# Graph neural network with dense aggregation layers and windowed edge attention

A Trainium2 kernel in raw Bass, and a series of changes to it. Each change is traced through the code, then its result is given.

SP loads the edge arrays, features and weights; DVE packs each edge into a six-field bf16 record in `tab`. SP stores `tab` to `flat` and rereads it as overlapping windows of 128 records, 16 records apart, into `etab`. For each 128-node tile Pool gathers one `etab` row per four-destination panel, `nswb` rounds per tile, while PE transposes the fields, ScalarE copies them out of PSUM, DVE forms one-hot matrices, and PE accumulates adjacency counts and aggregates in PSUM. A later loop over sweeps and turns of edge groups computes attention with a running maximum over windows of 48 destinations. Named semaphores order the engines against each other, and `link` makes DVE wait for its own instruction through `s_dve`.

## The inputs

The reference program's inputs, by name, type and shape:

~~~text
x: float32 [3125, 256]
src: int32 [53125]
dst: int32 [53125]
edge_weight: float32 [53125]
L0_gnn_W: float32 [256, 256]
L0_gnn_b: float32 [256]
L1_gnn_W_rel: float32 [256, 256]
L1_gnn_b_rel: float32 [256]
L1_gnn_W_root: float32 [256, 256]
L2_gnn_W: float32 [4, 256, 64]
L2_gnn_att: float32 [4, 128]
L3_gnn_W: float32 [256, 256]
L3_gnn_b: float32 [256]
~~~

## The kernel

This version passes the check below. Parts that the changes do not touch are left out, as marked.

~~~python
from contextlib import ExitStack
import numpy as np
import concourse.bass as bass
from concourse import mybir
ALU = mybir.AluOpType
ACT = mybir.ActivationFunctionType
AX_X = mybir.AxisListType.X
F32 = mybir.dt.float32
BF16 = mybir.dt.bfloat16
I32 = mybir.dt.int32
I16 = mybir.dt.int16
P = 128
WIN = 48
KC = 5
SLOTS = 5
BIG = 1e30
EPS = 1e-5
SLOPE = 0.01
NEG = -1000.0
PAN = 4
NPAN = P // PAN
HALF = NPAN // 2
QUAD = 4
QUADS = NPAN // QUAD
HQ = QUADS // 2
GRAN = 16
COLS = 416
FIELDS = 6
LO, CODE, W1, PID = 0, 1, 2, 5
DLO, DHI = 64, 50
DB = COLS // HALF
NOWHERE = 4095
def gnn_program(nc, x, src, dst, edge_weight, w0, b0, w_rel, b_rel, w_root, w_att, att, w3, b3, out):
    N, D = x.shape
    E = src.shape[0]
    H, _, F = w_att.shape
    EP = max(p for p in range(1, P + 1) if E % (p * KC * SLOTS) == 0)
    GROUPS = E // (EP * KC)
    TURNS = GROUPS // SLOTS
    NT = -(-N // P)
    NPAD = NT * P
    LAST = N - (NT - 1) * P
    ROWS = -(-E // GRAN)
    DEAD = ROWS
    TAIL = E - (P - 1) * COLS
    CGRP = COLS // GRAN
    MOST = -(-ROWS // (P // GRAN)) + 1
    assert TURNS > 2 and SLOTS % 2 and NPAD - N >= WIN and D == 2 * P
    assert 0 < TAIL <= COLS - GRAN and DEAD * GRAN + P <= P * COLS + GRAN and N < NOWHERE and NT * PAN <= 128 and DLO * DHI >= N and DB * HALF == COLS
    FH = F + 1
    PARTS = 3
    ZG = H * FH + H + H * PARTS // 2
    ES, ED = H * FH, H * FH + H
    HW = H * WIN
    SWEEPS = -(-N // WIN)
    AT = NT * P
    ctx = ExitStack()
    with ctx:
        def sb(name, shape, dt=F32):
            return ctx.enter_context(nc.sbuf_tensor(name, shape, dt))
        def sem(name):
            return ctx.enter_context(nc.semaphore(name))
        flat = nc.dram_tensor("edge_list", (P * COLS + GRAN, FIELDS), BF16, kind="Internal").ap()
        etab = nc.dram_tensor("edge_rows", (ROWS + 1, P * FIELDS), BF16, kind="Internal").ap()
        atab = nc.dram_tensor("adjacency", (NT, P, AT), F32, kind="Internal").ap()
        ztab = nc.dram_tensor("attention_rows", (NPAD, ZG), F32, kind="Internal").ap()
        iota_w = sb("iota_w", [P, WIN])
        ident = sb("ident", [P, P])
        ident16 = sb("ident16", [P, P], BF16)
        ones = sb("ones", [P, P])
        upper = sb("upper", [NPAN, NPAN])
        steps = sb("steps", [P, SWEEPS])
        wide = sb("wide", [P, SWEEPS])
        dstf = sb("dstf", [EP, GROUPS, KC])
        gmin = sb("gmin", [EP, GROUPS])
        gmax = sb("gmax", [EP, GROUPS])
        cmin = sb("cmin", [GROUPS, 1])
        cmax = sb("cmax", [GROUPS, 1])
        cspan = sb("cspan", [GROUPS, 1])
        dgmin = sb("dgmin", [GROUPS, 2, GROUPS])
        bmin = sb("bmin", [P, GROUPS])
        base_f = sb("base_f", [P, GROUPS])
        base_i = sb("base_i", [P, GROUPS], I32)
        span = sb("span", [P, 1])
# ... lines 85 to 201 left out
        banks = [ctx.enter_context(nc.psum_tensor(f"bank{i}", [P, 512], F32)) for i in range(8)]
# ... lines 203 to 245 left out
        def three(s):
            return 2 if s == SLOTS - 1 else s % 2
        def has(k, first, last):
            return not (first and k < 0 or last and k >= SLOTS)
        def tile_cols(t):
            return bass.ds(t * P, P)
        block = ctx.enter_context(nc.Block())
        @block.sync
        def _(sp):
            sp.wait_ge(s_pad, 1)
            def edges(a, d, extra, loaded):
                whole = bass.AP(d.tensor, d.offset, [[COLS, P - 1], [1, COLS + extra]])
                sp.dma_start(a[0:112, 0:COLS + extra], whole[0:112, :]).then_inc(loaded, 16)
                sp.dma_start(a[112:P - 1, 0:COLS + extra], whole[112:P - 1, :]).then_inc(loaded, 16)
                sp.dma_start(a[P - 1:P, 0:TAIL], d[(P - 1) * COLS:E].rearrange("(a e) -> a e", a=1)).then_inc(loaded, 16)
            edges(dst_e, dst, 1, ld_dst)
            edges(src_e, src, 0, ld_src)
            edges(w_e, edge_weight, 0, ld_ew)
            sp.dma_start(x_sb[:, 0:NT - 1, :], x[0:(NT - 1) * P, :].rearrange("(t p) f -> p t f", p=P)).then_inc(ld_x, 16)
            sp.dma_start(x_sb[0:LAST, NT - 1, :], x[(NT - 1) * P:N, :]).then_inc(ld_x, 16)
            sp.dma_start(w0_sb[:], w0.rearrange("(k p) o -> p k o", p=P)).then_inc(ld_wts, 16)
            sp.dma_start(w3_sb[:], w3.rearrange("(k p) o -> p k o", p=P)).then_inc(ld_wts, 16)
            sp.dma_start(wrel_r[:], w_rel.rearrange("(k p) i -> p k i", p=P)).then_inc(ld_wts, 16)
            sp.dma_start(wroot_r[:], w_root.rearrange("(k p) i -> p k i", p=P)).then_inc(ld_wts, 16)
            for k in range(2):
                sp.dma_start(watt_r[:, k, :].rearrange("p (h f) -> p h f", h=H),
                             w_att[:, k * P:(k + 1) * P, :].rearrange("h p f -> p h f")).then_inc(ld_wts, 16)
            sp.dma_start(att_b[:], att.partition_broadcast(P)).then_inc(ld_wts, 16)
            for j, b in enumerate((b0, b_rel, b3)):
                sp.dma_start(bias[:, j, :], b.partition_broadcast(P)).then_inc(ld_wts, 16)
            sp.dma_start(dst_i[:], dst.rearrange("(g p k) -> p g k", p=EP, k=KC)).then_inc(ld_dsti, 16)
            sp.wait_ge(s_tab, 6)
            sp.dma_start(flat[0:P * COLS, :].rearrange("(p e) f -> p e f", p=P), tab[:]).then_inc(s_flat, 16)
            sp.dma_start(flat[P * COLS:P * COLS + GRAN, :].rearrange("(a e) f -> a e f", a=1),
                         tab[P - 1:P, COLS - GRAN:COLS, :]).then_inc(s_flat, 16)
            sp.wait_ge(s_flat, 32)
            sp.dma_start(etab[:, :], bass.AP(flat.tensor, 0, [[GRAN * FIELDS, ROWS + 1], [1, P * FIELDS]])).then_inc(s_etab, 16)
            sp.wait_ge(s_nswb, 1)
            nswb = sp.value_load(nswb_i[0:1, 0:1], min_val=1, max_val=MOST)
            for t in range(NT):
                sp.wait_ge(c_wad, nswb * (QUADS * (t + 1)) + QUADS)
                sp.sem_inc(held, 1)
                sp.dma_start(atab[t], aw[t % 2].rearrange("p b d -> p (b d)")).then_inc(a_stored[t % 2], 16)
            def load_a(slot, t, loaded):
                sp.dma_start(slot.rearrange("p b d -> p (b d)"), atab[t]).then_inc(loaded, 16)
            for t in range(NT):
                s = t % 4
                if t == 0:
                    sp.wait_ge(s_wz, 1)
                    sp.wait_ge(s_wTc, 2)
                    sp.wait_ge(b_h, NT)
                    sp.wait_ge(a_stored[0], 16 * (NT - NT // 2))
                    sp.wait_ge(a_stored[1], 16 * (NT // 2))
                elif t == 2:
                    sp.wait_ge(c_oh, nswb * (2 * NT) + 2)
                    sp.sem_inc(held, 1)
                elif t >= 4:
                    sp.wait_ge(e1["dense"], t - 3)
# ... lines 304 to 343 left out
            for q in range(NT - 4, NT):
                n = P if q < NT - 1 else LAST
                sp.wait_ge(e3["xn"], q + 1)
                sp.dma_start(out[q * P:q * P + n, :], xnT[0:n, q % 2].rearrange("p k n -> p (k n)")).then_inc(
# ... lines 348 to 351 left out
        def _(pool):
            G = nc.gpsimd
            G.iota(ident[:], [[1, P]], base=0, channel_multiplier=-1, allow_small_or_imprecise_dtypes=True)
            G.iota(iota4, [[1, P], [0, QUAD]], base=0, channel_multiplier=0,
                   allow_small_or_imprecise_dtypes=True)
            G.iota(iota_w[:], [[1, WIN]], base=0, channel_multiplier=0, allow_small_or_imprecise_dtypes=True)
            G.iota(panel[:], [[NPAN, NT]], base=0, channel_multiplier=1, allow_small_or_imprecise_dtypes=True)
            G.iota(steps[:], [[WIN, SWEEPS]], base=WIN, channel_multiplier=0,
                   allow_small_or_imprecise_dtypes=True).then_inc(s_const, 1)
            pool.wait_ge(s_nswb, 1)
            nswb = pool.value_load(nswb_i[0:1, 0:1], min_val=1, max_val=MOST)
            pool.wait_ge(s_cur, 1)
            pool.wait_ge(s_etab, 16)
            pool.sem_inc(c_T, 1)
            pool.sem_inc(c_next, 1)
            def edge_rows(t, i):
                pool.wait_ge(c_T, i + 1)
                pool.wait_ge(c_next, i + 1)
                pool.sem_inc(held, 1)
                G.indirect_dma_start(out=raw.rearrange("p e f -> p (e f)"), out_offset=None, in_=etab[:, :],
                                     in_offset=bass.IndirectOffsetOnAxis(ap=cur[:, t:t + 1], axis=0)).then_inc(c_gath, 16)
                pool.wait_ge(c_gath, i * 16 + 16)
                pool.sem_inc(held, 1)
                G.tensor_scalar(cur[:, t:t + 1], cur[:, t:t + 1], float(P // GRAN), float(DEAD), ALU.add,
                                ALU.min).then_inc(c_next, 1)
                G.tensor_scalar(off, raw[:, :, PID].bitcast(I16), panel[:, t:t + 1], 256.0, ALU.is_equal,
                                ALU.mult).then_inc(c_off, 1)
                pool.wait_ge(c_off, i + 1)
                G.tensor_tensor(raw[:, :, CODE], raw[:, :, CODE], off, ALU.add).then_inc(c_raw, 1)
            for t in range(NT):
                if t >= 2:
                    pool.wait_ge(a_stored[t % 2], 16 * (t // 2))
                G.memset(aw[t % 2], 0.0).then_inc(c_zero, 1)
                with pool.Fori(0, nswb) as r:
                    edge_rows(t, nswb * t + r)
            edge_rows(NT - 1, nswb * NT)
            pool.wait_ge(c_dense, nswb * NT)
            pool.sem_inc(held, 1)
            G.memset(big1[:, 0:2 * NPAD], 0.0)
            G.memset(big1[:, 2 * NPAD:], 0.0).then_inc(acc_clear, 1)
            pool.wait_ge(e1["dense"], NT)
            pool.wait_ge(acc_clear, 1)
            G.memset(big2[:, 0:2 * NPAD], -BIG)
            G.memset(big2[:, 2 * NPAD:], -BIG).then_inc(cleared, 1)
            pool.wait_ge(z_stored[0], 16 * (NT - NT // 2))
            pool.wait_ge(z_stored[1], 16 * (NT // 2))
            pool.wait_ge(s_sweeps, 1)
            nsw = pool.value_load(nsw_i[0:1, 0:1], min_val=1, max_val=SWEEPS)
            with pool.Fori(0, nsw) as r:
                with pool.Fori(0, TURNS) as q:
                    for s in range(SLOTS):
                        pool.wait_ge(idx_ready[s], 16 * (r * TURNS + q + 1))
                        pool.sem_inc(held, 1)
                        for c in range(KC):
                            G.indirect_dma_start(
# ... lines 407 to 410 left out
        def _(act):
            S = nc.scalar
# ... lines 413 to 417 left out
            def scaled(t):
                act.wait_ge(b_h, t + 1)
                act.wait_ge(s_dinv, 1)
                if t >= 2:
                    act.wait_ge(b_p3, t - 1)
                h = out_banks[t % 2][:, 0:D]
                S.activation(u2[:, t % 2, :], h, ACT.Copy, scale=dinv[:, t:t + 1]).then_inc(b_y, 1)
                S.activation(y0p[:, t, 0, :], h, ACT.Copy, scale=dinv[:, t:t + 1]).then_inc(b_p1, 1)
            act.wait_ge(s_flat, 32)
            for t in range(NT + 1):
                if t < NT:
# ... lines 429 to 434 left out
            def digits(i, h, first=False):
                act.wait_ge(c_T, i + 2)
                if not first:
                    act.wait_ge(c_oh, i * 2 + (h - 1))
                S.copy(digs[h], digT[:, :, h * HALF:(h + 1) * HALF]).then_inc(c_dig, 1)
            def counts(i, q):
                act.wait_ge(c_quad, i * QUADS + (q + 1))
                S.copy(ac[:, :, q * QUAD * PAN:(q + 1) * QUAD * PAN],
                       cnt_banks[q % 2][:, 0:NT * QUAD * PAN].rearrange("p (b d) -> p b d", b=NT)).then_inc(c_cev, 1)
            def deviation(e, t):
                act.wait_ge(e["mv"], t + 1)
                S.activation(std[:, t % 2], mv[:, t % 2, 1:2], ACT.Sqrt, bias=epsc[:, :]).then_inc(e["std"], 1)
            def transposed(e, t, freed):
                act.wait_ge(e["T"], t + 1)
                if t >= 2:
                    act.wait_ge(freed, t - 1)
                S.copy(xnT[:, t % 2], xnT_bank.rearrange("p (k n) -> p k n", k=2)).then_inc(e["xnT"], 1)
            for h in range(2):
                digits(0, h, first=True)
            for t in range(NT + 2):
# ... lines 455 to 465 left out
                if t >= 2:
                    act.wait_ge(e0["rr"], t - 1)
                    S.copy(ybuf[:, t - 2, :], rr_bank[:, D:2 * D]).then_inc(e0["y"], 1)
                if 1 <= t <= NT:
                    transposed(e0, t - 1, e0["rr"])
# ... lines 471 to 489 left out
            def attention_turn(r, q, first=False, last=False):
                def copy_hots(k):
                    i = r * GROUPS + q * SLOTS + k
                    act.wait_ge(y["hotT_ps"], i + 1)
                    act.wait_ge(y["ed_ps"], i + SLOTS)
                    S.copy(hotT[:], hotT_bank[:, :, 0:EP]).then_inc(y["hotT_ready"], 1)
                def penalties(k):
                    s, i = k % SLOTS, r * GROUPS + q * SLOTS + k
                    act.wait_ge(y["hot_ready"], i + 1)
                    act.wait_ge(y["val_ready"], i + 1)
                    S.activation(pen[:, three(s)], hot16[:, s], ACT.Identity, bias=far[0:EP, :],
                                 scale=3 * BIG).then_inc(y["pen_ready"], 1)
                def exponentials(k):
                    s, i = k % SLOTS, r * GROUPS + q * SLOTS + k
                    act.wait_ge(y["dm_ready"], i + 1)
                    act.wait_ge(y["accmul"], i + 1)
                    S.activation(resc[:, three(s), :], dm[:, :], ACT.Exp).then_inc(y["resc_ready"], 1)
                    act.wait_ge(y["shifted"], i + 1)
                    act.wait_ge(y["slot_free"], i + SLOTS if s == 0 else i + SLOTS - 1)
                    S.activation(prob[:, s % 2, :, :], val[:, three(s), :, :], ACT.Exp).then_inc(y["prob_ready"], 1)
                if first:
# ... lines 511 to 524 left out
            def stage(t):
                if t >= SLOTS:
                    act.wait_ge(e2["y"], t - SLOTS + 1)
                S.copy(stg[0:FH, t % SLOTS], acc_h[0:FH, :, tile_cols(t)]).then_inc(e2["stg"], 1)
# ... lines 529 to 538 left out
                    act.wait_ge(e2["z"], t - 2)
                    S.copy(ybuf[:, t - 3, :], rr_bank[:, 0:D]).then_inc(e2["y3"], 1)
            for t in range(NT):
                deviation(e3, t)
        @block.vector
        def _(dve):
            n = [0]
            def link(ins):
                n[0] += 1
                ins.then_inc(s_dve, 1)
                dve.wait_ge(s_dve, n[0])
            V = nc.vector
            V.memset(x_sb[:, NT - 1, :], 0.0)
            V.memset(dst_e[96:P, :], NOWHERE)
            V.memset(src_e[96:P, :], 0)
            V.memset(w_e[96:P, :], 0.0).then_inc(s_pad, 1)
            V.memset(epsc[:], EPS)
            V.memset(far[:], -3 * BIG)
            V.memset(ones[:], 1.0)
            V.memset(wz[:], 0.0)
            dve.wait_ge(s_const, 1)
            link(V.tensor_scalar(upper[:], ident[0:NPAN, 0:NPAN], 0.0, None, ALU.is_gt))
            link(V.tensor_scalar(ident[:], ident[:], 0.0, None, ALU.is_equal))
            V.tensor_copy(ident16[:], ident[:])
            dve.wait_ge(ld_dst, 48)
            d = dst_e[:, 0:COLS]
            V.tensor_scalar(dlo_i, d, DLO - 1, None, ALU.bitwise_and)
            V.tensor_scalar(dhi_i, d, 6, None, ALU.logical_shift_right).then_inc(s_digits, 1)
            link(V.tensor_scalar(pid_i, d, 2, None, ALU.logical_shift_right))
            link(V.tensor_reduce(gq_i, pid_i.rearrange("p (g e) -> p g e", e=GRAN), AX_X, ALU.max))
            V.tensor_scalar(gqd_i[:, 0], gq_i, NPAN - 1, None, ALU.bitwise_and)
            link(V.tensor_scalar(gqd_i[:, 1], gq_i, 5, None, ALU.logical_shift_right))
            link(V.tensor_copy(gqd, gqd_i))
            V.tensor_tensor(gq_lo, iota_w[:, 0:NPAN].unsqueeze(1).to_broadcast([P, CGRP, NPAN]),
                            gqd[:, 0].unsqueeze(2).to_broadcast([P, CGRP, NPAN]), ALU.is_equal)
            V.tensor_tensor(gq_hi, iota_w[:, 0:NT].unsqueeze(1).to_broadcast([P, CGRP, NT]),
                            gqd[:, 1].unsqueeze(2).to_broadcast([P, CGRP, NT]), ALU.is_equal)
            link(V.tensor_tensor(later, dst_e[:, 1:COLS + 1], d, ALU.is_lt))
            V.tensor_reduce(disorder[:], later, AX_X, ALU.add).then_inc(s_gq, 1)
            V.tensor_copy(tab[:, :, PID].bitcast(I16), pid_i).then_inc(s_tab, 1)
            link(V.tensor_scalar(d_i, d, PAN - 1, None, ALU.bitwise_and))
            dve.wait_ge(ld_src, 48)
            V.tensor_scalar(lo_i, src_e, P - 1, None, ALU.bitwise_and)
            link(V.tensor_scalar(c_i, src_e, 5, 124, ALU.logical_shift_right, ALU.bitwise_and))
            V.tensor_copy(tab[:, :, LO], lo_i).then_inc(s_tab, 1)
            V.scalar_tensor_tensor(out=tab[:, :, CODE], in0=c_i, scalar=-256.0, in1=d_i, op0=ALU.add,
                                   op1=ALU.add).then_inc(s_tab, 1)
            dve.wait_ge(ld_ew, 48)
            rest = w_e
            for j in range(3):
                V.tensor_copy(tab[:, :, W1 + j], rest).then_inc(s_tab, 1)
                if j < 2:
                    dve.wait_ge(s_tab, 4 + j)
                    link(V.tensor_tensor(w_r[:, j], rest, tab[:, :, W1 + j], ALU.subtract))
                    rest = w_r[:, j]
            dve.wait_ge(s_dup, 1)
            def numbers(width):
                return iota4[:, 0:width].unsqueeze(1).to_broadcast([P, HQ, width, QUAD])
            def repeated(digit, width):
                return digit.rearrange("p (q c) -> p q c", q=HQ).unsqueeze(2).to_broadcast([P, HQ, width, QUAD])
            def digit_one_hots(b):
                j = b % 2
                if b >= 2:
                    dve.wait_ge(s_cnt, b - 1)
                sl = slice(b * HALF, (b + 1) * HALF)
                V.tensor_tensor(oh[j][0][:, :, 0:DLO], numbers(DLO), repeated(dlo[:, sl], DLO), ALU.is_equal)
                V.tensor_tensor(oh[j][1][:, :, 0:DHI], numbers(DHI), repeated(dhi[:, sl], DHI),
                                ALU.is_equal).then_inc(s_onehots, 1)
            for b in range(DB // 2):
                digit_one_hots(b)
            dve.wait_ge(s_hist, 1)
            V.tensor_scalar(sorted_[:], banks[5][:, NT:NT + 1], 0.0, None, ALU.is_equal)
            V.tensor_scalar(unsorted[:], banks[5][:, NT:NT + 1], 0.0, float(ROWS), ALU.is_gt, ALU.mult)
            link(V.tensor_copy(hist[:], banks[5][0:NPAN, 0:NT]))
            V.tensor_reduce(hmax[:], hist[:], AX_X, ALU.max).then_inc(s_histc, 1)
            for b in range(DB // 2, DB // 2 + 3):
                digit_one_hots(b)
            dve.wait_ge(s_colsum, 1)
            V.tensor_copy(colsum[:], banks[7][0:NT, 0:NPAN])
            V.tensor_reduce(most[:], banks[7][0:1, 2 * NPAN:3 * NPAN], AX_X, ALU.max).then_inc(s_colsumc, 1)
            dve.wait_ge(s_colsumc, 1)
            link(V.tensor_tensor(most[:], most[:], unsorted[0:1, :], ALU.max))
            link(V.tensor_copy(most_i[:], most[:]))
            link(V.tensor_scalar(most_i[:], most_i[:], 3, None, ALU.logical_shift_right))
            link(V.tensor_scalar(nswb_i[:], most_i[:], 1.0, None, ALU.add))
            V.tensor_copy(most[:], nswb_i[:]).then_inc(s_nswb, 1)
            for b in range(DB // 2 + 3, DB // 2 + 6):
                digit_one_hots(b)
            dve.wait_ge(s_first, 1)
            link(V.tensor_scalar(first_f[:], banks[7][0:NPAN, 4 * NPAN:4 * NPAN + NT], sorted_[0:NPAN, :], None, ALU.mult))
            V.tensor_scalar(cur[:], first_f[:], float(DEAD), None, ALU.min).then_inc(s_cur, 1)
            for b in range(DB // 2 + 6, DB):
                digit_one_hots(b)
            dve.wait_ge(ld_wts, 160)
            for k in range(2):
                V.tensor_copy(wz[:, k, 0:H * FH].rearrange("p (h f) -> p h f", h=H)[:, :, 0:F],
                              watt_r[:, k, :].rearrange("p (h f) -> p h f", h=H))
                for j, at_ in ((0, ES), (1, ED)):
                    tmp = u2[:, j, :].rearrange("p (h f) -> p h f", h=H)
                    link(V.tensor_tensor(tmp, watt_r[:, k, :].rearrange("p (h f) -> p h f", h=H),
                                         att_b[:, :, j * F:(j + 1) * F], ALU.mult))
                    link(V.tensor_reduce(wz[:, k, at_:at_ + H], tmp, AX_X, ALU.add))
            V.tensor_copy(unsorted[:], epsc[:]).then_inc(s_wz, 1)
            for m in range(2):
# ... lines 643 to 646 left out
            link(V.tensor_copy(dstf[:], dst_i[:]))
            V.tensor_reduce(gmin[:], dstf[:], AX_X, ALU.min)
            V.tensor_reduce(gmax[:], dstf[:], AX_X, ALU.max).then_inc(s_gm, 1)
            dve.wait_ge(s_gmT, 1)
            V.tensor_reduce(cmin[:], banks[6][0:GROUPS, 0:EP], AX_X, ALU.min)
            link(V.tensor_reduce(cmax[:], banks[6][0:GROUPS, EP:2 * EP], AX_X, ALU.max))
            link(V.tensor_tensor(cspan[:], cmax[:], cmin[:], ALU.subtract))
            V.tensor_scalar(dgmin[:, 0, :], ident[0:GROUPS, 0:GROUPS], cmin[:, 0:1], None, ALU.mult)
            V.tensor_scalar(dgmin[:, 1, :], ident[0:GROUPS, 0:GROUPS], cspan[:, 0:1], None, ALU.mult).then_inc(s_dg, 1)
            dve.wait_ge(s_bb, 1)
            V.tensor_copy(bmin[:], banks[7][:, 0:GROUPS])
# ... lines 658 to 662 left out
            V.tensor_copy(nsw_f[:], nsw_i[:]).then_inc(s_sweeps, 1)
            dve.wait_ge(s_cnt, DB)
            cnt = banks[0][0:DLO, 0:2 * NT].rearrange("p (t b) -> p b t", b=2)
            for b in range(2):
# ... lines 667 to 670 left out
            def xT_copy(t):
                dve.wait_ge(b_xT, t + 1)
                if t >= 2:
                    dve.wait_ge(b_h, t - 1)
                V.tensor_copy(xnT[:, t % 2].rearrange("p k n -> p (k n)"), banks[1 + 5 * (t % 2)][:, 0:D]).then_inc(b_xTc, 1)
# ... lines 676 to 689 left out
            def one_hot_lo(h):
                V.tensor_tensor(oh[h][0], numbers(P), repeated(digs[h][:, LO], P), ALU.is_equal)
            def one_hot_code(h):
                V.tensor_tensor(oh[h][1], numbers(NT * PAN), repeated(digs[h][:, CODE], NT * PAN), ALU.is_equal).then_inc(c_k, 1)
            def weighted(i, h, j):
                if j == 0:
                    dve.wait_ge(c_k, i * 2 + (h + 1))
                ins = V.tensor_tensor(oh[h][2][:, j], oh[h][1], repeated(digs[h][:, W1 + j], NT * PAN), ALU.mult)
                if j == 2:
                    ins.then_inc(c_oh, 1)
            def free_half(i, h, first=False):
                dve.wait_ge(c_dig, i * 2 + (h + 1))
                if not first:
                    dve.wait_ge(c_quad, i * QUADS + (QUADS // 2 * (h + 1) - QUADS))
            def add_weights(t, i, q):
                dve.wait_ge(c_quad, i * QUADS + (q + 1))
                dve.wait_ge(c_wad, i * QUADS + (q + 1))
                part = aw[t % 2][:, :, q * QUAD * PAN:(q + 1) * QUAD * PAN]
                V.tensor_tensor(part, part, w_banks[q % 2][:, 0:NT * QUAD * PAN].rearrange("p (b d) -> p b d", b=NT),
                                ALU.add).then_inc(c_wad, 1)
            def variance(e, t):
                link(V.bn_stats(stats[:, t % 2, :], u2[:, t % 2, :]))
                V.bn_aggr(mv[:, t % 2, :], stats[:, t % 2, :]).then_inc(e["mv"], 1)
            def normalise(e, t, to):
                dve.wait_ge(e["std"], t + 1)
                link(V.reciprocal(rstd[:, t % 2], std[:, t % 2]))
                V.tensor_scalar(to, u2[:, t % 2, :], mv[:, t % 2, 0:1], rstd[:, t % 2], ALU.subtract,
                                ALU.mult).then_inc(e["xn"], 1)
            def sums0(t):
                u = u2[:, t % 2, :]
                dve.wait_ge(c_dense, nswb * (t + 1))
                V.scalar_tensor_tensor(out=u, in0=out_banks[t % 2][:, 0:D], scalar=dinv[:, t:t + 1], in1=bias[:, 0, :],
                                       op0=ALU.mult, op1=ALU.add).then_inc(e0["u"], 1)
                dve.wait_ge(e0["u"], t + 1)
                link(V.scalar_tensor_tensor(out=u, in0=u, scalar=0.0, in1=x_sb[:, t, :], op0=ALU.max, op1=ALU.add))
                variance(e0, t)
            def residual(t):
                dve.wait_ge(e0["y"], t + 1)
                link(V.tensor_tensor(x_sb[:, t, :], rr_bank[:, 0:D], x_sb[:, t, :], ALU.add))
                V.tensor_tensor(x_sb[:, t, :], x_sb[:, t, :], bias[:, 1, :], ALU.add).then_inc(e0["res"], 1)
            for h in range(2):
                free_half(0, h, first=True)
                one_hot_code(h)
                one_hot_lo(h)
                for j in range(3):
                    weighted(0, h, j)
            for t in range(NT + 2):
                if t < NT:
                    dve.wait_ge(c_zero, t + 1)
                    with dve.Fori(0, nswb) as r:
                        i = nswb * t + r
                        for q in range(4):
                            add_weights(t, i, q)
                        free_half(i + 1, 0)
                        one_hot_code(0)
                        add_weights(t, i, 4)
                        one_hot_lo(0)
                        add_weights(t, i, 5)
                        weighted(i + 1, 0, 0)
# ... lines 749 to 788 left out
            def attention_turn(r, q, first=False, last=False):
                bases = {}
                def window_base(k):
                    if k not in bases:
                        bases[k] = dve.value_load(base_i[0:1, bass.ds(q * SLOTS + k, 1)], min_val=0, max_val=NPAD - WIN)
                    return bases[k]
                def number(k):
                    return r * GROUPS + q * SLOTS + k
                def relative(k):
                    s, g = k % SLOTS, q * SLOTS + k
                    dve.wait_ge(y["slot_free"], number(k) + 1)
                    V.tensor_scalar(rel[:, s, :], dstf[:, bass.ds(g, 1), :].rearrange("p a k -> p (a k)"),
                                    base_f[0:EP, bass.ds(g, 1)], None, ALU.subtract).then_inc(y["relok"], 1)
                def one_hots(k):
                    dve.wait_ge(y["relok"], number(k) + 1)
                    V.tensor_tensor(hot16[:, k % SLOTS], iota_w[0:EP, :].unsqueeze(1).to_broadcast([EP, KC, WIN]),
                                    rel[:, k % SLOTS, :].unsqueeze(2).to_broadcast([EP, KC, WIN]),
                                    ALU.is_equal).then_inc(y["hot_ready"], 1)
                def logits_ed(k):
                    dve.wait_ge(y["ed_ps"], number(k) + SLOTS + 1)
                    V.tensor_reduce(lg[:, 4], ed_bank[0:EP, 0:KC * PARTS * H].rearrange(
                        "p (c j h) -> p c h j", c=KC, j=PARTS), AX_X, ALU.add).then_inc(y["lg"], 1)
                def logits_sum(k):
                    dve.wait_ge(gathered[k % SLOTS], 16 * KC * (r * TURNS + q + k // SLOTS + 1))
                    dve.wait_ge(y["lg"], 5 * number(k) + 6)
                    V.tensor_tensor(lg[:, 0], rows[0:EP, k % SLOTS, :, ES:ES + H], lg[:, 4], ALU.add).then_inc(y["lg"], 1)
                def logits_leaky(k):
                    dve.wait_ge(y["lg"], 5 * number(k) + 7)
                    V.scalar_tensor_tensor(out=lg[:, 1], in0=lg[:, 0], scalar=SLOPE, in1=lg[:, 0], op0=ALU.mult,
                                           op1=ALU.max).then_inc(y["lg"], 1)
                def logits_zero(k):
                    dve.wait_ge(y["lg"], 5 * number(k) + 8)
                    V.tensor_scalar(lg[:, 2], lg[:, 1], 0.0, NEG, ALU.is_equal, ALU.mult).then_inc(y["lg"], 1)
                def logits_done(k):
                    dve.wait_ge(y["lg"], 5 * number(k) + 9)
                    V.tensor_tensor(lg[:, 3], lg[:, 1], lg[:, 2], ALU.add).then_inc(y["lg"], 1)
                def masked(k):
                    s, i = k % SLOTS, number(k)
                    dve.wait_ge(y["lg"], 5 * i + 10)
                    dve.wait_ge(y["pen_ready"], i + 1)
                    dve.wait_ge(y["prob_ready"], i + 2 if 2 <= s < SLOTS - 1 else i + 1)
                    V.tensor_tensor(val[:, three(s)].rearrange("p c (h w) -> p c h w", h=H),
                                    pen[:, three(s)].unsqueeze(2).to_broadcast([EP, KC, H, WIN]),
                                    lg[:, 3].unsqueeze(3).to_broadcast([EP, KC, H, WIN]), ALU.add).then_inc(y["val_ready"], 1)
                def partition_max(k):
                    s, i = k % SLOTS, number(k)
                    dve.wait_ge(y["val_ready"], i + 3)
                    dve.wait_ge(y["vmaxT"], i + 1)
                    V.tensor_reduce(vmax[:], val[:, three(s)].rearrange("p c w -> p w c"), AX_X, ALU.max).then_inc(
                        y["vmax_ready"], 1)
                def group_max(k):
                    dve.wait_ge(y["vmaxT"], number(k) + 2)
                    V.tensor_reduce(mg[:], vmaxT_bank[0:2 * WIN, 0:2 * EP].rearrange("p (k e) -> p k e", k=2), AX_X,
                                    ALU.max).then_inc(y["mg_ready"], 1)
                def max_diagonal(k):
                    dve.wait_ge(y["mg_ready"], number(k) + 2)
                    dve.wait_ge(y["mb"], number(k) + 1)
                    V.tensor_tensor(dg[:], ident[0:2 * WIN, 0:2 * WIN].unsqueeze(1).to_broadcast([2 * WIN, 2, 2 * WIN]),
                                    mg[:].unsqueeze(2).to_broadcast([2 * WIN, 2, 2 * WIN]), ALU.mult).then_inc(y["dg_ready"], 1)
                new = mnew[:].rearrange("p (h w) -> p h w", h=H)
                def new_max(k):
                    rwin = runmax[:, :, bass.ds(window_base(k), WIN)]
                    dve.wait_ge(y["mb"], number(k) + 2)
                    dve.wait_ge(y["rm_ready"], number(k) + 1)
                    V.tensor_tensor(new, rwin, mb_bank[:, 0:HW].rearrange("p (h w) -> p h w", h=H),
                                    ALU.max).then_inc(y["mnew_ready"], 1)
                def max_change(k):
                    dve.wait_ge(y["mnew_ready"], number(k) + 2)
                    dve.wait_ge(y["resc_ready"], number(k) + 1)
                    V.tensor_tensor(dm[:].rearrange("p (h w) -> p h w", h=H), runmax[:, :, bass.ds(window_base(k), WIN)], new,
                                    ALU.subtract).then_inc(y["dm_ready"], 1)
                def shifted(k):
                    s = k % SLOTS
                    V.tensor_tensor(val[:, three(s)], val[:, three(s)], mnew[0:EP].unsqueeze(1).to_broadcast([EP, KC, HW]),
                                    ALU.subtract).then_inc(y["shifted"], 1)
                def keep_max(k):
                    dve.wait_ge(y["dm_ready"], number(k) + 1)
                    V.tensor_scalar(runmax[:, :, bass.ds(window_base(k), WIN)], new, -BIG, None,
                                    ALU.max).then_inc(y["rm_ready"], 1)
                def rescale(k):
                    s, i = k % SLOTS, number(k)
                    awin = acc_h[0:FH, :, bass.ds(window_base(k), WIN)]
                    dve.wait_ge(y["resc_ready"], i + 2)
                    dve.wait_ge(y["added"], i + SLOTS)
                    V.tensor_tensor(awin, awin, resc[0:FH, three(s)].rearrange("p (h w) -> p h w", h=H), ALU.mult).then_inc(
                        y["accmul"], 1)
                def add_sums(k):
                    s, i = k % SLOTS, number(k)
                    awin = acc_h[0:FH, :, bass.ds(window_base(k), WIN)]
                    dve.wait_ge(y["accmul"], i + 3)
                    dve.wait_ge(y["slot_free"], i + SLOTS + 1)
                    V.tensor_tensor(awin, awin, sum_banks[three(s)][0:FH, 0:HW].rearrange("p (h w) -> p h w", h=H),
                                    ALU.add).then_inc(y["added"], 1)
# ... lines 882 to 899 left out
            with dve.Fori(0, nsw) as r:
                V.tensor_scalar(base_i[:], base_f[:], float(NPAD - WIN), None, ALU.min).then_inc(y["based"], 1)
                dve.wait_ge(y["based"], r + 1)
                dve.sem_inc(held, 1)
# ... lines 904 to 906 left out
                attention_turn(r, TURNS - 1, last=True)
                V.tensor_scalar(base_f[:], base_f[:], float(WIN), None, ALU.add).then_inc(y["moved"], 1)
                dve.wait_ge(y["moved"], r + 1)
            def attended(t):
# ... lines 911 to 938 left out
        def _(pe):
            mm = nc.tensor.matmul
            T = nc.tensor.transpose
            def count(b):
                j = b % 2
                pe.wait_ge(s_onehots, b + 1)
                for c in range(HALF):
                    ins = mm(banks[0][0:DLO, 0:DHI], oh[j][0][:, c // QUAD, 0:DLO, c % QUAD],
                             oh[j][1][:, c // QUAD, 0:DHI, c % QUAD],
                             start=(b == 0 and c == 0), stop=(b == DB - 1 and c == HALF - 1), skip_group_check=True)
                ins.then_inc(s_cnt, 1)
# ... lines 950 to 958 left out
            mm(banks[7][0:NT, 0:NPAN], hist[:], ones[0:NPAN, 0:NPAN], start=True, stop=True)
            T(banks[7][0:1, 2 * NPAN:3 * NPAN], hmax[:], ident[0:NPAN, 0:NPAN]).then_inc(s_colsum, 1)
            for b in range(DB // 2, DB // 2 + 3):
                count(b)
            pe.wait_ge(s_colsumc, 1)
            mm(banks[7][0:NPAN, 4 * NPAN:4 * NPAN + NT], upper[:], hist[:], start=True, stop=False)
            mm(banks[7][0:NPAN, 4 * NPAN:4 * NPAN + NT], colsum[:], upper[0:NT, 0:NT], start=False, stop=True).then_inc(
                s_first, 1)
            for b in range(DB // 2 + 3, DB):
# ... lines 968 to 975 left out
            T(banks[6][0:GROUPS, 0:EP], gmin[:], ident[0:EP, 0:EP])
            T(banks[6][0:GROUPS, EP:2 * EP], gmax[:], ident[0:EP, 0:EP]).then_inc(s_gmT, 1)
            pe.wait_ge(s_dg, 1)
            pe.wait_ge(s_cur, 1)
# ... lines 980 to 984 left out
            def turn_x(t):
                if t >= 2:
                    pe.wait_ge(b_xTc, t - 1)
                for k in range(2):
                    ins = T(banks[1 + 5 * (t % 2)][:, k * P:(k + 1) * P], x_sb[:, t, k * P:(k + 1) * P], ident[:, :])
                ins.then_inc(b_xT, 1)
# ... lines 991 to 1002 left out
            def turn_fields(i, t):
                pe.wait_ge(c_raw, i + 1)
                if t >= 2:
                    pe.wait_ge(e0["xnT"], t - 1)
                if t >= 0:
                    pe.wait_ge(c_dig, i * 2)
                pe.sem_inc(held, 1)
                for f in range(5):
                    ins = T(digT[:, f, :], raw[:, :, f], ident16[0:NPAN, 0:NPAN])
                ins.then_inc(c_T, 1)
# ... lines 1013 to 1028 left out
            def aggregate(t, i):
                pe.wait_ge(c_cev, i * QUADS + (QUADS + 2))
                for b in range(NT):
                    for j in range(3):
                        ins = mm(out_banks[t % 2][:, 0:D], ac[:, b, :], y0p[:, b, j, :], start=False, stop=False,
                                 skip_group_check=True)
                ins.then_inc(c_dense, 1)
            def turn_x_next(e, t, ready):
                pe.wait_ge(ready, t + 1)
                if t >= 1:
                    pe.wait_ge(e["xnT"], t)
                for k in range(2):
                    ins = T(xnT_bank[:, k * P:(k + 1) * P], x_sb[:, t, k * P:(k + 1) * P], ident[:, :])
                ins.then_inc(e["T"], 1)
            def relate(t):
                pe.wait_ge(e0["xnT"], t + 1)
                if t >= 1:
                    pe.wait_ge(e0["y"], t)
                    pe.wait_ge(e0["res"], t)
                for k in range(2):
                    ins = mm(rr_bank[:, 0:2 * D], xnT[:, t % 2, k, :], w_rr[:, k, :], start=(k == 0), stop=(k == 1))
                ins.then_inc(e0["rr"], 1)
            pe.wait_ge(b_p3, NT)
            pe.wait_ge(s_wTc, 2)
# ... lines 1053 to 1055 left out
            for t in range(NT + 2):
                if t < NT:
                    if t >= 2:
                        pe.wait_ge(e0["u"], t - 1)
                    for j in range(3):
                        mm(out_banks[t % 2][:, 0:D], ident16[:, :], y0p[:, t, j, :], start=(j == 0), stop=False,
# ... lines 1062 to 1086 left out
            def attention_inputs(t):
                pe.wait_ge(e1["xnT"], t + 1)
                if t >= 1:
                    pe.wait_ge(e1["zc"], t)
                for k in range(2):
                    ins = mm(rr_bank[:, 0:ED + H], xnT[:, t % 2, k, :], wz[:, k, :], start=(k == 0), stop=(k == 1))
                ins.then_inc(e1["z"], 1)
            pe.wait_ge(e0["res"], NT)
            pe.wait_ge(s_wz, 1)
            for t in range(NT + 2):
# ... lines 1097 to 1103 left out
                def number(k):
                    return r * GROUPS + q * SLOTS + k
# ... lines 1106 to 1130 left out
                def spread_max(k):
                    i = number(k)
                    pe.wait_ge(y["dg_ready"], i + 1)
                    pe.wait_ge(y["mnew_ready"], i + 1)
                    mm(mb_bank[:, 0:HW], ones[0:2 * WIN, :], dg[:].rearrange("p k w -> p (k w)"),
                       start=True, stop=True).then_inc(y["mb"], 1)
# ... lines 1137 to 1181 left out
            def turn_sums(t):
                pe.wait_ge(e2["stg"], t + 1)
                if t >= 2:
                    pe.wait_ge(e2["u"], t - 1)
                for h in range(H):
                    ins = T(banks[t % 2][:, h * FH:(h + 1) * FH], stg[0:FH, t % SLOTS, h, :], ident[0:FH, 0:FH])
                ins.then_inc(e2["y"], 1)
# ... lines 1189 to 1206 left out
_INS = ["x", "src", "dst", "edge_weight", "L0_gnn_W", "L0_gnn_b", "L1_gnn_W_rel", "L1_gnn_b_rel", "L1_gnn_W_root",
        "L2_gnn_W", "L2_gnn_att", "L3_gnn_W", "L3_gnn_b"]
def kernel(**inputs):
# ... lines 1210 to 1213 left out
    for name in _INS:
        a = np.ascontiguousarray(inputs[name])
        arrays[f"in_{name}"] = a
        args.append(nc.dram_tensor(f"in_{name}", a.shape, mybir.dt.from_np(a.dtype), kind="ExternalInput").ap())
    args.append(nc.dram_tensor("out_x", arrays["in_x"].shape, F32, kind="ExternalOutput").ap())
# ... lines 1219 to 1222 left out
~~~

## The check

Each version is built for the chip and then run in the instruction-level simulator with its race detector on. The run must end, and the outputs must be finite and agree with the reference within bounds. A version can fail by a data race (a PSUM bank conflict among them), a semaphore race, a deadlock, NaN or inf, wrong values, a read of memory that it has not written, or a refusal by the build. The simulator fills memory that was never written with NaN and refuses most reads of bytes that still belong to an earlier tile.

## Change 1, to the kernel above

~~~diff
--- before.py
+++ after.py
@@ -557,7 +557,7 @@
             V.memset(ones[:], 1.0)
             V.memset(wz[:], 0.0)
             dve.wait_ge(s_const, 1)
-            link(V.tensor_scalar(upper[:], ident[0:NPAN, 0:NPAN], 0.0, None, ALU.is_gt))
+            V.tensor_scalar(upper[:], ident[0:NPAN, 0:NPAN], 0.0, None, ALU.is_gt)
             link(V.tensor_scalar(ident[:], ident[:], 0.0, None, ALU.is_equal))
             V.tensor_copy(ident16[:], ident[:])
             dve.wait_ge(ld_dst, 48)
@@ -614,9 +614,8 @@
             for b in range(DB // 2, DB // 2 + 3):
                 digit_one_hots(b)
             dve.wait_ge(s_colsum, 1)
-            V.tensor_copy(colsum[:], banks[7][0:NT, 0:NPAN])
-            V.tensor_reduce(most[:], banks[7][0:1, 2 * NPAN:3 * NPAN], AX_X, ALU.max).then_inc(s_colsumc, 1)
-            dve.wait_ge(s_colsumc, 1)
+            V.tensor_copy(colsum[:], banks[7][0:NT, 0:NPAN]).then_inc(s_colsumc, 1)
+            link(V.tensor_reduce(most[:], banks[7][0:1, 2 * NPAN:3 * NPAN], AX_X, ALU.max))
             link(V.tensor_tensor(most[:], most[:], unsorted[0:1, :], ALU.max))
             link(V.tensor_copy(most_i[:], most[:]))
             link(V.tensor_scalar(most_i[:], most_i[:], 3, None, ALU.logical_shift_right))
@@ -724,7 +723,7 @@
                 link(V.scalar_tensor_tensor(out=u, in0=u, scalar=0.0, in1=x_sb[:, t, :], op0=ALU.max, op1=ALU.add))
                 variance(e0, t)
             def residual(t):
-                dve.wait_ge(e0["y"], t + 1)
+                dve.wait_ge(e0["rr"], t + 1)
                 link(V.tensor_tensor(x_sb[:, t, :], rr_bank[:, 0:D], x_sb[:, t, :], ALU.add))
                 V.tensor_tensor(x_sb[:, t, :], x_sb[:, t, :], bias[:, 1, :], ALU.add).then_inc(e0["res"], 1)
             for h in range(2):
~~~

The change drops the `link` on the write of `upper`, moves the `s_colsumc` increment from the `most` reduction to the `colsum` copy, and makes `residual` wait on `e0["rr"]` instead of `e0["y"]`. Two things are to be checked: whether DVE's reads of `banks[7]` and `rr_bank` stay apart from other engines' accesses to those banks, and whether `upper` is complete before PE reads it.

`s_colsumc` now rises at the `colsum` copy, while the `most` reduction still reads `banks[7][0:1, 2 * NPAN:3 * NPAN]`. PE's matmuls behind `pe.wait_ge(s_colsumc, 1)` write the same bank and quadrant, so that read is exposed. `residual` and ScalarE's `S.copy(ybuf[:, t - 2, :], rr_bank[:, D:2 * D])` both start on `e0["rr"]` and share a bank. Both are faults, but they lie far behind `s_const`. PE's printed reads of `upper` follow its wait on `s_colsumc`, which a much later DVE instruction raises, so `upper` itself is complete.

The pair met first follows `dve.wait_ge(s_const, 1)`. The `upper` instruction reads `ident[0:NPAN, 0:NPAN]` and now raises nothing. The next instruction overwrites all of `ident` in place, including that 32 × 32 corner. Its `link` wait on `s_dve` stands after it, so no semaphore separates the read from the write.

The Trainium skill's VectorE page says that the gap after an op is not a data-visibility fence and that a next op that is not held starts earlier, so program order alone is not shown to separate this pair. The check's race rule is broken: an unordered write of `ident` after a read.

Verdict: it fails with a data race.

Result: the version failed with a data race.

~~~text
RaceCondition: Single-core race (core 0)
WRITE(ident) without proper synchronization with prior op READ(ident) which is DVE instruction #9, but this WRITE is only synchronized with DVE instructions through #0.
Prior Instruction I-4298 : DVE TensorScalarPtr wait:S[s_const]>=1 out=[dt.float32@upper_set:[[32, 32], [1, 32]]] in=[dt.float32@ident_set:[[128, 32], [1, 32]], 0] op0=AluOpType.is_gt reverse0=False op1=AluOpType.bypass reverse1=False apply_transpose=False is_tensor_scalar_addr=False is_scalar_tensor_tensor=False is_tensor_tensor_scan=False negate_second_output=False 
[cut]
~~~

## Change 2, to the kernel above

~~~diff
--- before.py
+++ after.py
@@ -371,7 +371,6 @@
                 G.indirect_dma_start(out=raw.rearrange("p e f -> p (e f)"), out_offset=None, in_=etab[:, :],
                                      in_offset=bass.IndirectOffsetOnAxis(ap=cur[:, t:t + 1], axis=0)).then_inc(c_gath, 16)
                 pool.wait_ge(c_gath, i * 16 + 16)
-                pool.sem_inc(held, 1)
                 G.tensor_scalar(cur[:, t:t + 1], cur[:, t:t + 1], float(P // GRAN), float(DEAD), ALU.add,
                                 ALU.min).then_inc(c_next, 1)
                 G.tensor_scalar(off, raw[:, :, PID].bitcast(I16), panel[:, t:t + 1], 256.0, ALU.is_equal,
~~~

The change removes the `pool.sem_inc(held, 1)` that stands between the wait on `c_gath` and the update of `cur` in `edge_rows`. Two things are to be checked: whether the `c_gath` wait alone keeps both the write of `cur` and the read of `raw` behind the completed gather, and whether no wait on any engine relies on the count that this increment gave `held`.

In `edge_rows` the gather reads `cur[:, t:t + 1]` for its row indices and writes `raw`, adding 16 to `c_gath`. `pool.wait_ge(c_gath, i * 16 + 16)` stands ahead of the update of `cur` and of the read of `raw[:, :, PID]` in Pool's stream. Gather i + 1 waits for `c_next` at i + 2: one from the initial `pool.sem_inc(c_next, 1)` and one per `cur` update. So only one gather is in flight on `c_gath`, and by the Trainium skill's DMA page its full 16 means that all its data has landed. The remaining wait covers both instructions.

No printed line waits on `held`. It is raised by four engines: `sp.sem_inc(held, 1)`, `pe.sem_inc(held, 1)`, `dve.sem_inc(held, 1)`, and Pool's own `pool.sem_inc(held, 1)`. Where such increments are not ordered against each other, a partial count marks no particular step.

The handoffs here carry their own counts: `c_next` to the next gather, `c_off` at i + 1 to the `CODE` addition, `c_raw` at i + 1 to `turn_fields`, and `c_T` at i + 1 back to the gather that reuses `raw`. Each keeps its increments and its thresholds.

Verdict: it passes the check.

Result: the version passed the check.

## Change 3, to the kernel above

~~~diff
--- before.py
+++ after.py
@@ -614,9 +614,8 @@
             for b in range(DB // 2, DB // 2 + 3):
                 digit_one_hots(b)
             dve.wait_ge(s_colsum, 1)
-            V.tensor_copy(colsum[:], banks[7][0:NT, 0:NPAN])
-            V.tensor_reduce(most[:], banks[7][0:1, 2 * NPAN:3 * NPAN], AX_X, ALU.max).then_inc(s_colsumc, 1)
-            dve.wait_ge(s_colsumc, 1)
+            V.tensor_copy(colsum[:], banks[7][0:NT, 0:NPAN]).then_inc(s_colsumc, 1)
+            link(V.tensor_reduce(most[:], banks[7][0:1, 2 * NPAN:3 * NPAN], AX_X, ALU.max))
             link(V.tensor_tensor(most[:], most[:], unsorted[0:1, :], ALU.max))
             link(V.tensor_copy(most_i[:], most[:]))
             link(V.tensor_scalar(most_i[:], most_i[:], 3, None, ALU.logical_shift_right))
@@ -724,7 +723,7 @@
                 link(V.scalar_tensor_tensor(out=u, in0=u, scalar=0.0, in1=x_sb[:, t, :], op0=ALU.max, op1=ALU.add))
                 variance(e0, t)
             def residual(t):
-                dve.wait_ge(e0["y"], t + 1)
+                dve.wait_ge(e0["rr"], t + 1)
                 link(V.tensor_tensor(x_sb[:, t, :], rr_bank[:, 0:D], x_sb[:, t, :], ALU.add))
                 V.tensor_tensor(x_sb[:, t, :], x_sb[:, t, :], bias[:, 1, :], ALU.add).then_inc(e0["res"], 1)
             for h in range(2):
~~~

The change moves the `s_colsumc` increment from the `most` reduction to the `colsum` copy, orders the reduction by `link`, and makes `residual` wait on `e0["rr"]` instead of `e0["y"]`. Two things are to be checked: whether PE's `s_first` matmuls into `banks[7]` stay clear of DVE's `most` reduction there, and whether `residual`'s read of `rr_bank` stays clear of ScalarE's copy from that bank.

DVE passes `dve.wait_ge(s_colsum, 1)`, copies `colsum` and then reduces `banks[7][0:1, 2 * NPAN:3 * NPAN]`, columns 64 to 95 on partition 0. `s_colsumc` now rises when the copy completes; the reduction raises only `s_dve`. PE's `pe.wait_ge(s_colsumc, 1)` needs one count, so it passes after the copy and writes `banks[7][0:NPAN, 4 * NPAN:4 * NPAN + NT]`, partitions 0 to 31 from column 128. Each bank is `[P, 512]` fp32, one 2 KiB bank. The Trainium skill's PSUM page states that two engines on one bank and quadrant collide even at disjoint columns. The new `link` makes DVE wait for the reduction and does not hold PE, so PE's write and DVE's read are unordered.

For tile u, `residual` now waits for `e0["rr"]` at u + 1, as does ScalarE's copy of `rr_bank[:, D:2 * D]`. With `D == 2 * P`, `relate` writes 512 columns, one bank, so the two reads also collide. That is a second fault, but the `s_first` matmuls precede `relate` in PE's stream, so the race on `banks[7]` is met first.

Verdict: it fails with a data race.

Result: the version failed with a data race.

~~~text
PsumBankConflict: PSUM bank conflict (core 0): PE WRITE(bank7) and the earlier DVE READ(bank7) both use PSUM bank 7, partitions 0-31, and nothing orders them: the earlier instruction is DVE instruction #71 and engine PE is only synchronized with DVE instructions through #70. Two engines may not access one 2048-byte PSUM bank within the same 32-partition quadrant at the same time, reads included and whether or not their bytes overlap (here partitions 0-0 on DVE and 0-31 on PE): the bank is one single-ported RAM per partition and the hardware does not arbitrate. On trn2 the NEFF runs to completion and NRT reports TRAINIUM_NC_ERROR_TYPE_PSUM_COLLISION (NRT_EXEC_COMPLETED_WITH_ERR, code 1004), a colliding read can return corrupted data and a colliding Activation or DVE write is mostly dropped; measured for every pairing of a PE write, an Activation read or write and a DVE read or write in one block, clean across quadrants and across banks. Order the two with a semaphore wait, or put them on different banks. (neuron-cc's scheduler fences such pairs, in a pass concourse does not run; Tile serializes the accesses to each PSUM bank.)
[cut]
~~~
